# A change to a kernel

A Trainium2 kernel in Tile for eight cores. Each change is traced through the code before it is run; then its result is given, and at the end why.

## The inputs

From the reference program:

~~~python
kernel_name = 'mk_xattn_ffn_d2_seqx_r8_9f516b'
~~~

The reference program's inputs, by name, type and shape, before any split over the cores:

~~~text
x: bfloat16 [128, 64, 128]
ctx_1024: bfloat16 [128, 64, 128]
L0_ffn_w1: bfloat16 [512, 128]
L0_ffn_conv_w: bfloat16 [512, 1, 3]
L0_ffn_conv_b: bfloat16 [512]
L0_ffn_w2: bfloat16 [128, 512]
L1_ffn_w1: bfloat16 [512, 128]
L1_ffn_w2: bfloat16 [128, 512]
~~~

## The kernel

This version passes the check below.

~~~python
import numpy as np
from concourse import mybir, bass
from concourse.libnrt import PhysicalAddress, get_dma_mask_from_physical as dma_mask, logical_to_physical_core_id as l2p
from concourse.kernels.custom_comms.operand import DstId, remote_transfer
BF = mybir.dt.bfloat16
F32 = mybir.dt.float32
F16 = mybir.dt.float16
ACT = mybir.ActivationFunctionType
ALU = mybir.AluOpType
AX = mybir.AxisListType
ENG = mybir.EngineType
B = 16
NT = 8
H = 512
MAGIC = 1536.0
AFLOOR = 1e-5 * 1e-5 ** 0.5
PHASES = [("gelu_t", (0, 1, 2, 3)), ("silu", (0, 1, 2, 3)), ("exp", (0, 1, 2)), ("gelu", (0, 1)), ("exp", (3,)), ("gelu", (2, 3))]
BIAS = [[6208, -1647, -3597, -935], [1857, -1548, -3000, -4500], [0, -1500, -3000, -4697], [0, -5139, -3807, -6733]]
LOAD_D, LOAD_A = 1.57, 0.75
def input_shard_spec():
    s = (("core_a", "core_b", "hbm"), None, None)
    return {"x": s, "ctx_1024": s}
def _tables():
    import ml_dtypes
    bf = ml_dtypes.bfloat16
    p = np.arange(128)
    t = (p % 64).astype(np.float64)
    d = np.arange(128)
    f = 1.0 / 10000.0 ** (2.0 * (d % 4) / 8.0)
    ang = t[:, None] * f[None, :]
    cos = np.cos(ang)
    sin = np.sin(ang) * np.where(d % 8 < 4, -1.0, 1.0)[None, :]
    ident = np.eye(128)
    slope = 2.0 ** (-(2 * np.arange(8)[None, :] + (p // 64)[:, None] + 1) / 2.0)
    w = np.exp(slope * ((p % 64)[:, None] - 63.0))[:, :, None] * ((p // 64)[:, None, None] == np.arange(2))
    w = np.repeat(w.reshape(128, 16), 8, axis=1)
    cst = np.concatenate([ident, cos, sin, w], axis=1).astype(np.float32).astype(bf)
    mask = (((p // 8) % 4)[:, None] == np.arange(4)[None, :]).astype(np.float32)
    return cst, ident.astype(np.float16), mask
class Op:
    __slots__ = ("i", "alts", "preds", "succs", "alloc", "frees", "prio", "start", "fin", "pick", "table", "left", "bias", "at", "feeds", "phase")
class Sched:
    LOAD = {"D": LOAD_D, "A": LOAD_A}
    LAT = {"D": 75, "A": 150, "P": 70, "T": 200, "X": 0, "O": 0}
    def __init__(self, units):
        self.ops, self.wr, self.rd = [], {}, {}
        self.units = {k: [(0.0, u) for u in v] for k, v in units.items()}
        self.holder = {}
    def add(self, alts, r=(), w=(), alloc=None, free=(), table=None, bias=0.0, at=0.0, g=None):
        o = Op()
        o.i, o.alts, o.alloc, o.frees, o.table, o.bias, o.at = len(self.ops), alts, alloc, list(free), table, bias, at
        o.phase = None if table is None else next(i for i, p in enumerate(PHASES) if p[0] == table and g in p[1])
        o.preds, o.succs = set(), []
        for k in r:
            o.preds.update(self.wr.get(k, ()))
        for k in w:
            o.preds.update(self.wr.get(k, ()))
            o.preds.update(self.rd.get(k, ()))
        for k in r:
            self.rd.setdefault(k, []).append(o)
        for k in w:
            if k in r or not self.rd.get(k):
                self.wr.setdefault(k, []).append(o)
            else:
                self.wr[k] = [o]
            self.rd[k] = []
        o.preds.discard(o)
        self.ops.append(o)
        return o
    def lat(self, a, b):
        if a == b:
            return 127 if a == "D" else (100 if a == "A" else 0)
        return self.LAT[a] + (50 if b == "T" else 0)
    def run(self):
        for o in self.ops:
            for p in o.preds:
                p.succs.append(o)
        for o in reversed(self.ops):
            e, c = min(((a[0], a[1]) for a in o.alts), key=lambda x: x[1])
            o.prio = c + max((s.prio + self.lat(e, s.alts[0][0]) for s in o.succs), default=0.0)
        for o in self.ops:
            o.feeds = next((q.phase for q in o.succs if q.table and o.alloc and o.alloc[0] == "A"), None)
            o.prio += o.bias
            o.left = len(o.preds)
        ready = [o for o in self.ops if not o.left]
        free_at = {}
        left = [sum(o.phase == i for o in self.ops) for i in range(len(PHASES))]
        cur, tab = 0, PHASES[0][0]
        nfree = {}
        for o in self.ops:
            for f in o.frees:
                nfree[f] = nfree.get(f, 0) + 1
        held, freed = {}, {}
        order = []
        while ready:
            cand = []
            while cur < len(PHASES) and not left[cur]:
                cur += 1
            for o in ready:
                if (o.phase is not None and o.phase != cur) or (o.feeds is not None and o.feeds > cur):
                    continue
                t_unit = 0.0
                if o.alloc:
                    kind = o.alloc[0]
                    if not self.units[kind]:
                        continue
                    t_unit = min(q[0] for q in self.units[kind])
                best = None
                for e, c, fn in o.alts:
                    t = max([free_at.get(e, 0.0), t_unit, o.at] + [p.fin + self.lat(p.pick[0], e) for p in o.preds])
                    if o.table and o.table != tab:
                        t += 1283.0
                    score = t + c * (1 + self.LOAD.get(e, 0.0))
                    if best is None or score < best[4]:
                        best = (t, c, e, fn, score)
                cand.append((best, o))
            t0 = min(c[0][0] for c in cand)
            e0 = min(cand, key=lambda c: (c[0][0], -c[1].prio))[0][2]
            best, o = max((c for c in cand if c[0][2] == e0 and c[0][0] <= t0 + 40), key=lambda c: c[1].prio)
            t, c, e, fn, _ = best
            o.start, o.fin, o.pick = t, t + c, (e, c, fn)
            free_at[e] = o.fin
            if o.table:
                left[o.phase] -= 1
                tab = o.table
            if o.alloc:
                kind, key = o.alloc
                u = min(self.units[kind], key=lambda q: q[0])
                self.units[kind].remove(u)
                held[key] = (kind, u[1])
                self.holder[key] = u[1]
            for f in o.frees:
                nfree[f] -= 1
                freed[f] = max(freed.get(f, 0.0), o.fin + 60)
                if not nfree[f]:
                    kind, u = held[f]
                    self.units[kind].append((freed[f], u))
            ready.remove(o)
            order.append(o)
            for s in o.succs:
                s.left -= 1
                if not s.left:
                    ready.append(s)
        assert len(order) == len(self.ops)
        self.order = order
        for o in sorted(order, key=lambda o: (o.start, o.i)):
            o.pick[2]()
def dv(n, mode=1, ptr=0):
    return 62 + n / (0.96 * mode) + 67 * ptr
def ac(n, psum=True, ap=0):
    return (51 if psum else 93) + 0.833 * n + 93 * ap
def pl(n):
    return 340 + 0.62 * n
def kernel(tc, ins, outs):
    nc = tc.nc
    V, S, G, T = nc.vector, nc.scalar, nc.gpsimd, nc.tensor
    x, ctx, out = ins["x"], ins["ctx_1024"], outs[0]
    U, NG = 2, 4
    UD = U * 128
    cst_np, id16_np, mask_np = _tables()
    with tc.sbuf_pool(name="sb", bufs=1) as sb, tc.psum_pool(name="ps", bufs=1) as ps:
        def st(shape, dt, name):
            return sb.tile(shape, dt, name=name)
        def gt(shape, dt, name):
            return [sb.tile(shape, dt, name=f"{name}{g}") for g in range(NG)]
        pa_ = [ps.tile([128, 512], F32, name=f"pa{i}") for i in range(3)]
        pb_ = [ps.tile([128, 512], F32, name=f"pb{i}") for i in range(5)]
        sch = Sched({"A": pa_, "B": pb_})
        add, unit = sch.add, sch.holder
        xs = gt([128, U, 128], BF, "xs")
        ctk = st([128, NT, 128], BF, "ctk")
        cst = st([128, 512], BF, "cst")
        mask = st([128, 4], F32, "mask")
        id16 = st([128, 128], F16, "id16")
        wsrc = [ins["L0_ffn_w1"], ins["L0_ffn_w2"], ins["L1_ffn_w1"], ins["L1_ffn_w2"]]
        wt = [st([128, 512], BF, f"w{i}") for i in range(4)]
        cwB = st([128, 1536], BF, "cwB")
        cb = st([128, 512], BF, "cb")
        cbs = st([128, 512], BF, "cbs")
        cdup = st([128, B, 128], BF, "cdup")
        ident, cosT, sinT = cst[:, 0:128], cst[:, 128:256], cst[:, 256:384]
        w8 = cst[:, 384:512].rearrange("p (h e) -> p h e", e=8)
        def load_x(g):
            nc.sync.dma_start(out=xs[g][:], in_=x[g * 2 * U:(g + 1) * 2 * U].rearrange("(k b) i d -> (b i) k d", b=2))
        def load_w(i):
            src = wsrc[i][:].rearrange("(p c) d -> p (c d)", c=4) if i % 2 == 0 else wsrc[i][:]
            nc.sync.dma_start(out=wt[i][:], in_=src)
        def load_cdup():
            for h in range(2):
                nc.sync.dma_start(out=cdup[64 * h:64 * h + 64], in_=ctx[:].rearrange("b j d -> j b d"))
        def X(at, fn, key):
            add([("X", 0.001, fn)], w=[key], at=at)
        ld = nc.sync.dma_start
        X(2330, lambda: load_x(0), ("xs", 0))
        X(2660, lambda: ld(out=cst[:], in_=nc.inline_tensor(cst_np, name="cst_c")[:]), "cst")
        X(3080, lambda: load_x(1), ("xs", 1))
        X(4550, lambda: ld(out=ctk[:], in_=ctx[:].rearrange("(k b) i d -> (b i) k d", b=2)), "ctk")
        X(4950, lambda: load_w(0), ("wt", 0))
        X(5300, lambda: load_x(2), ("xs", 2))
        X(5650, lambda: load_x(3), ("xs", 3))
        X(5950, lambda: ld(out=id16[:], in_=nc.inline_tensor(id16_np, name="id16_c")[:]), "id16")
        X(6990, lambda: ld(out=cwB[:], in_=ins["L0_ffn_conv_w"][:].rearrange("o a k -> a (o k)").to_broadcast([128, 1536])), "cwB")
        X(7400, lambda: ld(out=cb[:], in_=ins["L0_ffn_conv_b"][:].rearrange("(a o) -> a o", a=1).to_broadcast([128, 512])), "cb")
        X(7770, lambda: load_w(1), ("wt", 1))
        X(7900, lambda: ld(out=mask[:], in_=nc.inline_tensor(mask_np, name="mask_c")[:]), "mask")
        X(8190, lambda: load_w(2), ("wt", 2))
        X(8590, lambda: load_w(3), ("wt", 3))
        X(11500, load_cdup, "cdup")
        mhalf = st([128, U], F32, "mhalf")
        ones1 = st([128, 128], BF, "ones1")
        m1536 = st([128, 1], F32, "m1536")
        p1536 = st([128, 1], F32, "p1536")
        hBD = gt([128, U, 128], BF, "hBD")
        xqP = gt([128, 3, 2 * U, 64], BF, "xqP")
        VBD = st([128, B, 8, 18], BF, "VBD")
        onesf = st([128, 128], F32, "onesf")
        KBD = st([128, B, 4, 64], BF, "KBD")
        def small_consts():
            V.memset(mhalf[:], -0.5)
            V.memset(ones1[:], 1.0)
            V.memset(m1536[:], -MAGIC)
            V.memset(p1536[:], MAGIC)
        def first_table():
            S.activation(warm[:], mhalf[:], ACT.Gelu_apprx_tanh)
        warm = st([128, U], F32, "warm")
        add([("D", 150, small_consts)], w=["mhalf", "ones1", "m1536"], bias=1e5)
        add([("A", 1500, first_table)], r=["mhalf"], w=["warm"], bias=2e5)
        for g in range(NG):
            add([("D", 200, lambda g=g: V.memset(hBD[g][:], 0.0))], w=[("hBD", g, 0), ("hBD", g, 1)], bias=9e4)
            def pads(g=g):
                V.memset(xqP[g][:, 0, :, 0:1], 0.0)
                V.memset(xqP[g][:, 2, :, 63:64], 0.0)
            add([("D", 130, pads)], w=[("pad", g)], bias=8e4)
        add([("P", 135, lambda: G.memset(onesf[:], 1.0))], w=["onesf"], bias=1e5)
        def P2(ap):
            return ap.rearrange("p a b -> p (a b)")
        def bfu(key):
            return unit[key][:].bitcast(BF)
        def hfu(key):
            return unit[key][:].bitcast(F16)
        def alt(dn, an, fd, fa):
            return [("D", dn, fd), ("A", an, fa)]
        ctT = st([128, NT, 128], BF, "ctT")
        for hf in range(2):
            def tr(hf=hf):
                for k in range(4):
                    T.transpose(bfu(("ctT", hf))[:, k * 128:(k + 1) * 128], ctk[:, hf * 4 + k, :], ident)
            add([("T", 428, tr)], r=["ctk", "cst"], w=[("pctT", hf)], alloc=("B", ("ctT", hf)))
            o = P2(ctT[:, hf * 4:hf * 4 + 4, :])
            add(alt(331, 478, lambda o=o, hf=hf: V.tensor_copy(out=o, in_=bfu(("ctT", hf))[:, 0:512]),
                    lambda o=o, hf=hf: S.copy(o, bfu(("ctT", hf))[:, 0:512])),
                r=[("pctT", hf)], w=[("ctT", hf)], free=[("ctT", hf)])
        def stats(src, sk, tag, g, bias, ic=None):
            stt = st([128, U, 6], F32, f"st_{tag}{g}")
            mv = st([128, U, 2], F32, f"mv_{tag}{g}")
            rs = st([128, U], F32, f"rs_{tag}{g}")
            ve = st([128, U], F32, f"ve_{tag}{g}")
            for k in range(U):
                add([("D", 202, lambda k=k: V.bn_stats(out=stt[:, k, :], in_=src[:, k, :]))], r=[sk(k)],
                    w=[("st", tag, g, k)], bias=bias)
                add([("D", 75, lambda k=k: V.bn_aggr(out=mv[:, k, :], in_=stt[:, k, :]))], r=[("st", tag, g, k)],
                    w=[("mv", tag, g, k)], bias=bias)
            mvk = [("mv", tag, g, k) for k in range(U)]
            if ic is None:
                add([("P", 182, lambda: G.tensor_scalar(out=ve[:], in0=mv[:, :, 1], scalar1=1e-5, scalar2=None, op0=ALU.add)),
                     ("D", 70, lambda: V.tensor_scalar(out=ve[:], in0=mv[:, :, 1], scalar1=1e-5, scalar2=None, op0=ALU.add))],
                    r=mvk, w=[("ve", tag, g)], bias=bias)
            else:
                add([("P", 345, lambda: G.tensor_scalar(out=ve[:], in0=mv[:, :, 1], scalar1=iv2[:, ic:ic + 1], scalar2=ev2[:, ic:ic + 1],
                                                        op0=ALU.mult, op1=ALU.add))],
                    r=mvk + [("iv2", ic), ("ev2", ic)], w=[("ve", tag, g)], bias=bias)
            add([("P", 345 + 160 * U, lambda: G.tensor_tensor(out=rs[:], in0=ve[:], in1=mhalf[:], op=ALU.pow))],
                r=[("ve", tag, g), "mhalf"], w=[("rs", tag, g)], bias=bias)
            return mv, rs, mvk
        xr1, xr2, xr3 = (gt([128, U, 128], F32, f"xr{i}_") for i in (1, 2, 3))
        mine = gt([128, U, 128], BF, "mine")
        for g in range(NG):
            bi = BIAS[0][g]
            mv, rs, mvk = stats(xs[g], lambda k, g=g: ("xs", g), "a", g, bi)
            xn = st([128, U, 128], BF, f"xn1_{g}")
            for k in range(U):
                add([("D", 223, lambda k=k, g=g, xn=xn, mv=mv, rs=rs: V.tensor_scalar(
                    out=xn[:, k, :], in0=xs[g][:, k, :], scalar1=mv[:, k, 0:1], scalar2=rs[:, k:k + 1],
                    op0=ALU.subtract, op1=ALU.mult))], r=[("xs", g), mvk[k], ("rs", "a", g)], w=[("xn", g, k)], bias=bi)
            def tr(g=g, xn=xn):
                for k in range(U):
                    T.transpose(bfu(("xnT", g))[:, k * 128:(k + 1) * 128], xn[:, k, :], ident)
            add([("T", 214, tr)], r=[("xn", g, k) for k in range(U)] + ["cst"], w=[("pxnT", g)], alloc=("B", ("xnT", g)), bias=bi)
            xnT = st([128, U, 128], BF, f"xnT1_{g}")
            add(alt(dv(UD, 2), ac(UD), lambda g=g, xnT=xnT: V.tensor_copy(out=P2(xnT[:]), in_=bfu(("xnT", g))[:, 0:UD]),
                    lambda g=g, xnT=xnT: S.copy(P2(xnT[:]), bfu(("xnT", g))[:, 0:UD])),
                r=[("pxnT", g)], w=[("xnT", g)], free=[("xnT", g)], bias=bi)
            def zmm(g=g, xnT=xnT):
                pz = unit[("z", g)]
                for k in range(U):
                    for b in range(2):
                        T.matmul(pz[64 * b:64 * b + 64, k * 64:(k + 1) * 64], ctT[:, g * U + k, 64 * b:64 * b + 64],
                                 xnT[:, k, 64 * b:64 * b + 64], start=True, stop=True)
            add([("T", 240, zmm)], r=[("xnT", g), ("ctT", g // 2)], w=[("pz", g)], alloc=("B", ("z", g)), bias=bi)
            gz = st([128, U, 64], BF, f"gz{g}")
            add([("A", ac(U * 64), lambda g=g, gz=gz: S.activation(P2(gz[:]), unit[("z", g)][:, 0:U * 64], ACT.Gelu_apprx_tanh))],
                r=[("pz", g)], w=[("gz", g)], table="gelu_t", bias=bi, g=g)
            for b in range(2):
                def hm(b=b, g=g, gz=gz):
                    sl = slice(64 * b, 64 * b + 64)
                    V.tensor_tensor(out=hBD[g][sl, :, 64 * b:64 * b + 64], in0=gz[sl],
                                    in1=unit[("z", g)][sl, 0:U * 64].rearrange("p (a b) -> p a b", a=U), op=ALU.mult)
                add([("D", dv(U * 64), hm)], r=[("gz", g), ("pz", g), ("hBD", g, b)], w=[("hBD", g, b)], free=[("z", g)], bias=bi)
            def ymm(g=g):
                for k in range(U):
                    T.matmul(unit[("y", g)][:, k * 128:(k + 1) * 128], hBD[g][:, k, :], ctk[:, g * U + k, :], start=True, stop=True)
            add([("T", 180, ymm)], r=[("hBD", g, 0), ("hBD", g, 1), "ctk"], w=[("py", g)], alloc=("B", ("y", g)), bias=bi)
            add([("D", dv(UD), lambda g=g: V.tensor_tensor(out=P2(xr1[g][:]), in0=unit[("y", g)][:, 0:UD], in1=P2(xs[g][:]), op=ALU.add))],
                r=[("py", g), ("xs", g)], w=[("xr1", g, k) for k in range(U)], free=[("y", g)], bias=bi)
        asum = st([128, 4], F32, "asum")
        mc, inv, iv2, ev2 = (st([128, 4], F32, n) for n in ("mc", "inv", "iv2", "ev2"))
        wT = [st([128, 4, 128], BF, f"wT{i}") for i in range(4)]
        Wk = st([128, 3, 512], BF, "Wk")
        for i in range(4):
            jk = st([128, 512], BF, f"junk{i}")
            add([("A", 613, lambda i=i, jk=jk: S.activation(jk[:], wt[i][:], ACT.Abs, accum_out=asum[:, i:i + 1]))],
                r=[("wt", i)], w=[("asum", i)])
        for ws in ((0,), (1,), (2, 3)):
            sl = slice(ws[0], ws[-1] + 1)
            add([("T", 216, lambda sl=sl, ws=ws: T.matmul(unit[("tot", ws)][:, 0:len(ws)], onesf[:], asum[:, sl], start=True, stop=True))],
                r=[("asum", i) for i in ws] + ["onesf"], w=[("ptot", ws)], alloc=("B", ("tot", ws)))
            add([("D", 70, lambda sl=sl, ws=ws: V.tensor_scalar(out=mc[:, sl], in0=unit[("tot", ws)][:, 0:len(ws)], scalar1=1.0 / 65536.0,
                                                               scalar2=1e-5, op0=ALU.mult, op1=ALU.max))],
                r=[("ptot", ws)], w=[("mc", i) for i in ws], free=[("tot", ws)])
            add([("D", 81, lambda sl=sl: V.reciprocal(out=inv[:, sl], in_=mc[:, sl]))], r=[("mc", ws[0])], w=[("inv", i) for i in ws])
            if ws[0] != 1:
                add([("P", 150, lambda sl=sl: G.tensor_tensor(out=iv2[:, sl], in0=inv[:, sl], in1=inv[:, sl], op=ALU.mult))],
                    r=[("inv", ws[0])], w=[("iv2", ws[0])])
                add([("P", 345, lambda sl=sl: G.tensor_scalar(out=ev2[:, sl], in0=iv2[:, sl], scalar1=1e-5, scalar2=0.0, op0=ALU.mult, op1=ALU.add))],
                    r=[("iv2", ws[0])], w=[("ev2", ws[0])])
            for i in ws:
                tr_, tq = (st([128, 512], F16, f"{n}{i}") for n in ("tr", "tq"))
                def rnd(eng, i=i, tr_=tr_):
                    eng.tensor_scalar(out=tr_[:], in0=wt[i][:], scalar1=inv[:, i:i + 1], scalar2=MAGIC, op0=ALU.mult, op1=ALU.add)
                add([("D", 263, lambda rnd=rnd: rnd(V)), ("P", 659, lambda rnd=rnd: rnd(G))], r=[("wt", i), ("inv", i)], w=[("trd", i)])
                add([("D", 197, lambda tq=tq, tr_=tr_: V.tensor_scalar(out=tq[:], in0=tr_[:], scalar1=MAGIC + 1, scalar2=MAGIC - 1,
                                                                    op0=ALU.min, op1=ALU.max))], r=[("trd", i)], w=[("tt", i)])
                def tr(i=i, t=tq):
                    tv = t[:].rearrange("p (c d) -> p c d", c=4) if i % 2 == 0 else t[:].rearrange("p (o c) -> p c o", c=4)
                    for c in range(4):
                        T.transpose(hfu(("wT", i))[:, c * 128:(c + 1) * 128], tv[:, c, :], id16[:])
                add([("T", 428, tr)], r=[("tt", i), "id16"], w=[("pwT", i)], alloc=("B", ("wT", i)))
                sg = -1.0 if i % 2 == 0 else 1.0
                add(alt(331, 571, lambda i=i, sg=sg: V.tensor_scalar(out=P2(wT[i][:]), in0=hfu(("wT", i))[:, 0:512], scalar1=-MAGIC, scalar2=sg,
                                                                    op0=ALU.add, op1=ALU.mult),
                        lambda i=i, sg=sg: S.activation(P2(wT[i][:]), hfu(("wT", i))[:, 0:512], ACT.Identity,
                                                        bias=(m1536 if sg > 0 else p1536)[:], scale=sg)),
                    r=[("pwT", i), "m1536"], w=[("wT", i)], free=[("wT", i)])
                if i == 0:
                    cwv = cwB[:].rearrange("q (p c k) -> q k c p", c=4, k=3)
                    for k in range(3):
                        def wk(eng, k=k):
                            eng.tensor_tensor(out=Wk[:, k, :].rearrange("q (c p) -> q c p", c=4), in0=wT[0][:], in1=cwv[:, k], op=ALU.mult)
                        add([("D", 602, lambda wk=wk: wk(V)), ("P", 1342, lambda wk=wk: wk(G))],
                            r=[("wT", 0), "cwB"], w=[("Wk", k)])
        add([("P", 660, lambda: G.tensor_scalar(out=cbs[:].rearrange("a (c p) -> a c p", c=4), in0=cb[:].rearrange("a (p c) -> a c p", c=4),
                                                  scalar1=1.0 / 128.0, scalar2=0.0, op0=ALU.mult, op1=ALU.add))], r=["cb"], w=["cbs"])
        def in_quant(g, xin, sk, tag, ic, bi):
            mv, rs, mvk = stats(xin, sk, tag, g, bi, ic)
            a, e, s, em = (st([128, U], F32, f"{n}_{tag}{g}") for n in ("a", "e", "s", "em"))
            c = st([128, U, 128], F32, f"c_{tag}{g}")
            u = st([128, U, 128], F16, f"u_{tag}{g}")
            for k in range(U):
                add([("A", 293, lambda k=k: S.activation(c[:, k, :], xin[:, k, :], ACT.Identity, bias=mv[:, k, 0:1], scale=-1.0)),
                     ("P", 421, lambda k=k: G.tensor_scalar(out=c[:, k, :], in0=xin[:, k, :], scalar1=-1.0, scalar2=mv[:, k, 0:1],
                                                            op0=ALU.mult, op1=ALU.add))],
                    r=[mvk[k], sk(k)], w=[("c", tag, g, k)], bias=bi)
            ck = [("c", tag, g, k) for k in range(U)]
            add([("D", dv(UD), lambda: V.tensor_reduce(out=a[:], in_=c[:], axis=AX.X, op=ALU.max, apply_absolute_value=True))],
                r=ck, w=[("a", tag, g)], bias=bi)
            add([("D", 70, lambda: V.tensor_scalar(out=e[:], in0=a[:], scalar1=AFLOOR, scalar2=1.0 / 127.0, op0=ALU.max, op1=ALU.mult))],
                r=[("a", tag, g)], w=[("e", tag, g)], bias=bi)
            add([("D", 81, lambda: V.reciprocal(out=s[:], in_=e[:]))], r=[("e", tag, g)], w=[("s", tag, g)], bias=bi)
            for k in range(U):
                def quant(eng, k=k):
                    eng.tensor_scalar(out=u[:, k, :], in0=c[:, k, :], scalar1=s[:, k:k + 1], scalar2=MAGIC, op0=ALU.mult, op1=ALU.add)
                add([("D", 198, lambda quant=quant: quant(V)), ("P", 421, lambda quant=quant: quant(G))],
                    r=[ck[k], ("s", tag, g)], w=[("u", tag, g, k)], bias=bi)
            add([("P", 150, lambda: G.tensor_tensor(out=em[:], in0=e[:], in1=rs[:], op=ALU.mult))],
                r=[("e", tag, g), ("rs", tag, g)], w=[("em", tag, g)], bias=bi)
            return u, em
        def ffn_tail(g, hid, hk, xin, sk, xout, ok, ic, tag, bi):
            a, dq, r, dm = (st([128, U], F32, f"{n}_{tag}{g}") for n in ("ha", "hd", "hr", "hdm"))
            hq = st([128, U, 512], F16, f"hq_{tag}{g}")
            hT = st([128, U * 4, 128], BF, f"hT_{tag}{g}")
            for k in range(U):
                add([("D", dv(512), lambda k=k: V.tensor_reduce(out=a[:, k:k + 1], in_=hid[k][:], axis=AX.X, op=ALU.max,
                                                                apply_absolute_value=True))],
                    r=[hk(k)], w=[("ha", tag, g, k)], bias=bi)
            hak = [("ha", tag, g, k) for k in range(U)]
            add([("D", 70, lambda: V.tensor_scalar(out=dq[:], in0=a[:], scalar1=1e-5, scalar2=1.0 / 127.0, op0=ALU.max, op1=ALU.mult))],
                r=hak, w=[("hd", tag, g)], bias=bi)
            add([("D", 81, lambda: V.reciprocal(out=r[:], in_=dq[:]))], r=[("hd", tag, g)], w=[("hr", tag, g)], bias=bi)
            add([("P", 345, lambda: G.tensor_scalar(out=dm[:], in0=dq[:], scalar1=mc[:, ic:ic + 1], scalar2=0.0, op0=ALU.mult, op1=ALU.add)),
                 ("D", 130, lambda: V.tensor_scalar(out=dm[:], in0=dq[:], scalar1=mc[:, ic:ic + 1], scalar2=None, op0=ALU.mult))],
                r=[("hd", tag, g), ("mc", ic)], w=[("hdm", tag, g)], bias=bi)
            for k in range(U):
                def q(eng, k=k):
                    eng.tensor_scalar(out=hq[:, k, :], in0=hid[k][:], scalar1=r[:, k:k + 1], scalar2=MAGIC, op0=ALU.mult, op1=ALU.add)
                add([("P", 659, lambda q=q: q(G)), ("D", 264, lambda q=q: q(V))], r=[hk(k), ("hr", tag, g)], w=[("hq", tag, g, k)], bias=bi)
                uk = ("hT", tag, g, k)
                def tr(k=k, uk=uk):
                    for c in range(4):
                        T.transpose(hfu(uk)[:, c * 128:(c + 1) * 128], hq[:, k, c * 128:(c + 1) * 128], id16[:])
                add([("T", 428, tr)], r=[("hq", tag, g, k), "id16"], w=[("phT", tag, g, k)], alloc=("B", uk), bias=bi)
                o = P2(hT[:, k * 4:k * 4 + 4, :])
                add(alt(331, 571, lambda o=o, uk=uk: V.tensor_scalar(out=o, in0=hfu(uk)[:, 0:512], scalar1=-MAGIC, scalar2=None, op0=ALU.add),
                        lambda o=o, uk=uk: S.activation(o, hfu(uk)[:, 0:512], ACT.Identity, bias=m1536[:])),
                    r=[("phT", tag, g, k), "m1536"], w=[uk], free=[uk], bias=bi)
                pk = ("po", tag, g, k)
                def mm(k=k, pk=pk):
                    for c in range(4):
                        T.matmul(unit[pk][:, 0:128], hT[:, k * 4 + c, :], wT[ic][:, c, :], start=(c == 0), stop=(c == 3))
                add([("T", 450, mm)], r=[uk, ("wT", ic)], w=[("ppo", tag, g, k)], alloc=("B", pk), bias=bi)
                add([("D", 263, lambda k=k, pk=pk: V.scalar_tensor_tensor(out=xout[:, k, :], in0=unit[pk][:, 0:128], scalar=dm[:, k:k + 1],
                                                                          in1=xin[:, k, :], op0=ALU.mult, op1=ALU.add))],
                    r=[("ppo", tag, g, k), sk(k), ("hdm", tag, g)], w=[ok(k)], free=[pk], bias=bi)
        for g in range(NG):
            bi = BIAS[1][g]
            sk = lambda k, g=g: ("xr1", g, k)
            u, em = in_quant(g, xr1[g], sk, "b", 0, bi)
            v = st([128, U, 128], BF, f"v2_{g}")
            for k in range(U):
                def deq(eng, k=k, u=u, v=v, em=em):
                    eng.tensor_scalar(out=v[:, k, :], in0=u[:, k, :], scalar1=-MAGIC, scalar2=em[:, k:k + 1], op0=ALU.add, op1=ALU.mult)
                add([("D", 163, lambda deq=deq: deq(V)), ("P", 700, lambda deq=deq: deq(G))],
                    r=[("u", "b", g, k), ("em", "b", g)], w=[("v", g, k)], bias=bi)
            def tr(g=g, v=v):
                for k in range(U):
                    T.transpose(bfu(("vT", g))[:, k * 128:(k + 1) * 128], v[:, k, :], ident)
            add([("T", 214, tr)], r=[("v", g, k) for k in range(U)] + ["cst"], w=[("pvT", g)], alloc=("B", ("vT", g)), bias=bi)
            def ctr(eng, g=g):
                o = xqP[g][:, 1].rearrange("p b i -> p (b i)")
                eng(o, bfu(("vT", g))[:, 0:UD])
            add(alt(dv(UD, 2), ac(UD), lambda ctr=ctr: ctr(lambda o, i: V.tensor_copy(out=o, in_=i)), lambda ctr=ctr: ctr(S.copy)),
                r=[("pvT", g)], w=[("xq", g, 1)], free=[("vT", g)], bias=bi)
            add([("D", 130, lambda g=g: V.tensor_copy(out=xqP[g][:, 0, :, 1:64], in_=xqP[g][:, 1, :, 0:63])),
                 ("P", 330, lambda g=g: G.tensor_copy(out=xqP[g][:, 0, :, 1:64], in_=xqP[g][:, 1, :, 0:63]))],
                r=[("xq", g, 1), ("pad", g)], w=[("xq", g, 0)], bias=bi)
            add([("D", 130, lambda g=g: V.tensor_copy(out=xqP[g][:, 2, :, 0:63], in_=xqP[g][:, 1, :, 1:64])),
                 ("P", 330, lambda g=g: G.tensor_copy(out=xqP[g][:, 2, :, 0:63], in_=xqP[g][:, 1, :, 1:64]))],
                r=[("xq", g, 1), ("pad", g)], w=[("xq", g, 2)], bias=bi)
            hid = []
            for k in range(U):
                hd = st([128, 512], BF, f"hidb{g}_{k}")
                hid.append(hd)
                pk = ("ph", "b", g, k)
                def mm(g=g, k=k, pk=pk):
                    for n, s_ in enumerate((1, 0, 2)):
                        T.matmul(unit[pk][:], xqP[g][:, s_, 2 * k:2 * k + 2, :], Wk[:, s_, :], start=(n == 0), stop=False)
                    T.matmul(unit[pk][:], ones1[:], cbs[:], start=False, stop=True)
                add([("T", 1708, mm)], r=[("xq", g, i) for i in range(3)] + [("Wk", i) for i in range(3)] + ["cbs", "ones1"],
                    w=[pk], alloc=("A", pk), bias=bi)
                add([("A", 478, lambda hd=hd, pk=pk: S.activation(hd[:], unit[pk][:], ACT.Silu))], r=[pk], w=[("hid", "b", g, k)],
                    free=[pk], table="silu", bias=bi, g=g)
            ffn_tail(g, hid, lambda k, g=g: ("hid", "b", g, k), xr1[g], sk, xr2[g], lambda k, g=g: ("xr2", g, k), 1, "b", bi)
        kc = st([128, NT, 128], BF, "kc")
        ks = st([128, NT, 128], BF, "ks")
        def rot(eng, o, i, n, r):
            ov = o.rearrange("p k (h r f) -> p (k h) r f", r=2, f=4)
            iv = i.rearrange("p k (h r f) -> p (k h) r f", r=2, f=4)
            sv = sinT.rearrange("p (h r f) -> p h r f", r=2, f=4)
            eng.tensor_tensor(out=ov[:, :, r, :], in0=iv[:, :, 1 - r, :], in1=sv[:, 0:1, r, :].to_broadcast([128, n * 16, 4]), op=ALU.mult)
        KT = st([128, NT * 128], BF, "KT")
        for hf in range(2):
            sl = slice(hf * 4, hf * 4 + 4)
            add([("P", 1050, lambda sl=sl: G.tensor_tensor(out=kc[:, sl], in0=ctk[:, sl], in1=cosT.unsqueeze(1).to_broadcast([128, 4, 128]), op=ALU.mult))],
                r=["ctk", "cst"], w=[("kc", hf)])
            for r in range(2):
                add([("P", 600, lambda sl=sl, r=r: rot(G, ks[:, sl], ctk[:, sl], 4, r))], r=["ctk", "cst"], w=[("ks", hf, r)])
            def mm(hf=hf):
                pk = unit[("KT", hf)]
                for k in range(4):
                    T.matmul(pk[:, k * 128:(k + 1) * 128], kc[:, hf * 4 + k, :], ident, start=True, stop=False)
                    T.matmul(pk[:, k * 128:(k + 1) * 128], ks[:, hf * 4 + k, :], ident, start=False, stop=True)
            add([("T", 856, mm)], r=[("kc", hf), ("ks", hf, 0), ("ks", hf, 1), "cst"], w=[("pKT", hf)], alloc=("B", ("KT", hf)))
            add([("A", 478, lambda hf=hf: S.copy(KT[:, hf * 512:(hf + 1) * 512], unit[("KT", hf)][:]))], r=[("pKT", hf)], w=[("KT", hf)],
                free=[("KT", hf)])
            for h in range(4):
                bs = slice(hf * 8, hf * 8 + 8)
                ki = KT[:, hf * 512:(hf + 1) * 512].rearrange("p (b j) -> p b j", j=64)
                add([("P", 659, lambda h=h, bs=bs, ki=ki: G.tensor_scalar(out=KBD[:, bs, h, :], in0=ki, scalar1=mask[:, h:h + 1], scalar2=0.0,
                                                                         op0=ALU.mult, op1=ALU.add)),
                     ("A", 613, lambda h=h, bs=bs, ki=ki: S.activation(KBD[:, bs, h, :], ki, ACT.Copy, scale=mask[:, h:h + 1]))],
                    r=[("KT", hf), "mask"], w=[("KBD", hf, h)])
        for h in range(2):
            bs = slice(8 * h, 8 * h + 8)
            vo = VBD[:, bs].rearrange("p b hp (a e) -> p b (hp a) e", e=9)
            add([("P", 2000, lambda bs=bs, vo=vo: G.tensor_tensor(
                out=vo[:, :, :, 0:8], in0=cdup[:, bs].rearrange("p b (h e) -> p b h e", e=8),
                in1=w8.unsqueeze(1).to_broadcast([128, 8, 16, 8]), op=ALU.mult))], r=["cdup", "cst"], w=[("VBD", h, 0)])
            add([("P", 250, lambda vo=vo: G.tensor_copy(out=vo[:, :, :, 8], in_=w8[:, :, 0].unsqueeze(1).to_broadcast([128, 8, 16])))],
                r=["cst"], w=[("VBD", h, 1)])
        vk = [("VBD", h, i) for h in range(2) for i in range(2)]
        for g in range(NG):
            bi = BIAS[2][g]
            sk = lambda k, g=g: ("xr2", g, k)
            mv, rs, mvk = stats(xr2[g], sk, "c", g, bi)
            nmr = st([128, U], F32, f"nmr{g}")
            add([("D", 131, lambda mv=mv, rs=rs, nmr=nmr: V.scalar_tensor_tensor(out=nmr[:], in0=mv[:, :, 0], scalar=-1.0, in1=rs[:],
                                                                              op0=ALU.mult, op1=ALU.mult))],
                r=mvk + [("rs", "c", g)], w=[("nmr", g)], bias=bi)
            n3, qc, qs, QT = (st([128, U, 128], BF, f"{n}{g}") for n in ("n3_", "qc", "qs", "QT"))
            for k in range(U):
                add([("A", 387, lambda k=k, g=g, n3=n3, rs=rs, nmr=nmr: S.activation(n3[:, k, :], xr2[g][:, k, :], ACT.Identity,
                                                                                 scale=rs[:, k:k + 1], bias=nmr[:, k:k + 1])),
                     ("P", 421, lambda k=k, g=g, n3=n3, rs=rs, nmr=nmr: G.tensor_scalar(
                         out=n3[:, k, :], in0=xr2[g][:, k, :], scalar1=rs[:, k:k + 1], scalar2=nmr[:, k:k + 1], op0=ALU.mult, op1=ALU.add))],
                    r=[sk(k), ("rs", "c", g), ("nmr", g)], w=[("n3", g, k)], bias=bi)
            n3k = [("n3", g, k) for k in range(U)]
            def cosq(eng, qc=qc, n3=n3):
                eng.tensor_tensor(out=qc[:], in0=n3[:], in1=cosT.unsqueeze(1).to_broadcast([128, U, 128]), op=ALU.mult)
            add([("D", dv(UD, 2), lambda cosq=cosq: cosq(V)), ("P", 590, lambda cosq=cosq: cosq(G))], r=n3k + ["cst"], w=[("qc", g)], bias=bi)
            for r in range(2):
                add([("D", 135, lambda r=r, qs=qs, n3=n3: rot(V, qs[:], n3[:], U, r)),
                     ("P", 360, lambda r=r, qs=qs, n3=n3: rot(G, qs[:], n3[:], U, r))], r=n3k + ["cst"], w=[("qs", g, r)], bias=bi)
            def mm(g=g, qc=qc, qs=qs):
                pq = unit[("q", g)]
                for k in range(U):
                    T.matmul(pq[:, k * 128:(k + 1) * 128], qc[:, k, :], ident, start=True, stop=False)
                    T.matmul(pq[:, k * 128:(k + 1) * 128], qs[:, k, :], ident, start=False, stop=True)
            add([("T", 450, mm)], r=[("qc", g), ("qs", g, 0), ("qs", g, 1), "cst"], w=[("pq", g)], alloc=("B", ("q", g)), bias=bi)
            add(alt(dv(UD), ac(UD), lambda g=g, QT=QT: V.tensor_copy(out=P2(QT[:]), in_=unit[("q", g)][:, 0:UD]),
                    lambda g=g, QT=QT: S.copy(P2(QT[:]), unit[("q", g)][:, 0:UD])), r=[("pq", g)], w=[("QT", g)], free=[("q", g)], bias=bi)
            PT = st([128, 4, 512], BF, f"PT{g}")
            att = st([128, U, 128], F32, f"att{g}")
            rec = st([128, 32], F32, f"rec{g}")
            pov = ("pv", g)
            for q in range(4):
                pk = ("sc", g, q)
                def mm(g=g, q=q, pk=pk, QT=QT):
                    rw = slice(32 * q, 32 * q + 32)
                    n = 0
                    for k in range(2):
                        for b in range(2):
                            for pr in range(2):
                                T.matmul(unit[pk][:, n * 64:(n + 1) * 64], KBD[rw, (g * U + k) * 2 + b, 2 * pr:2 * pr + 2, :],
                                         QT[rw, k, 64 * b:64 * b + 64], start=True, stop=True, tile_position=(32 * q, 0))
                                n += 1
                add([("T", 420, mm)], r=[("QT", g), *[("KBD", g // 2, h) for h in range(4)]], w=[pk], alloc=("A", pk), bias=bi)
                add([("A", 478, lambda q=q, pk=pk, PT=PT: S.activation(PT[:, q, :], unit[pk][:], ACT.Exp, scale=8.0 ** -0.5))],
                    r=[pk], w=[("PT", g, q)], free=[pk], table="exp", bias=bi, g=g)
                def pv(g=g, q=q, PT=PT):
                    po = unit[("pv", g)]
                    for k in range(2):
                        for b in range(2):
                            for pr in range(2):
                                hp = 2 * q + pr
                                n = (k * 2 + b) * 2 + pr
                                T.matmul(po[64 * b:64 * b + 64, k * 144 + hp * 18:k * 144 + hp * 18 + 18],
                                         PT[:, q, n * 64:(n + 1) * 64], VBD[:, (g * U + k) * 2 + b, hp, :], start=True, stop=True)
                add([("T", 270, pv)], r=[("PT", g, q)] + vk, w=[("ppv", g, q)], alloc=("B", pov) if q == 0 else None, bias=bi)
                if q:
                    sch.ops[-1].preds.update(sch.wr[("ppv", g, 0)])
            ppk = [("ppv", g, q) for q in range(4)]
            def ov(g=g):
                return unit[("pv", g)][:, 0:288].rearrange("p (h e) -> p h e", e=9)
            add([("D", 265, lambda ov=ov, rec=rec: V.reciprocal(out=rec[:], in_=ov()[:, :, 8]))], r=ppk, w=[("rec", g)], free=[pov], bias=bi)
            add([("D", dv(UD), lambda ov=ov, rec=rec, att=att: V.tensor_tensor(
                out=att[:].rearrange("p k (h e) -> p (k h) e", e=8), in0=ov()[:, :, 0:8],
                in1=rec[:].unsqueeze(2).to_broadcast([128, 32, 8]), op=ALU.mult))], r=ppk + [("rec", g)], w=[("att", g)], free=[pov], bias=bi)
            add([("P", 679, lambda g=g, att=att: G.tensor_tensor(out=xr3[g][:], in0=att[:], in1=xr2[g][:], op=ALU.add)),
                 ("D", dv(UD), lambda g=g, att=att: V.tensor_tensor(out=xr3[g][:], in0=att[:], in1=xr2[g][:], op=ALU.add))],
                r=[("att", g)] + [sk(k) for k in range(U)], w=[("xr3", g, k) for k in range(U)], bias=bi)
        for g in range(NG):
            bi = BIAS[3][g]
            sk = lambda k, g=g: ("xr3", g, k)
            u, em = in_quant(g, xr3[g], sk, "d", 2, bi)
            def tr(g=g, u=u):
                for k in range(U):
                    T.transpose(hfu(("uT", g))[:, k * 128:(k + 1) * 128], u[:, k, :], id16[:])
            add([("T", 214, tr)], r=[("u", "d", g, k) for k in range(U)] + ["id16"], w=[("puT", g)], alloc=("B", ("uT", g)), bias=bi)
            xqT = st([128, U, 128], BF, f"xqT{g}")
            add(alt(dv(UD, 2), ac(UD, ap=1), lambda g=g, xqT=xqT: V.tensor_scalar(out=P2(xqT[:]), in0=hfu(("uT", g))[:, 0:UD], scalar1=-MAGIC,
                                                                                scalar2=None, op0=ALU.add),
                    lambda g=g, xqT=xqT: S.activation(P2(xqT[:]), hfu(("uT", g))[:, 0:UD], ACT.Identity, bias=m1536[:])),
                r=[("puT", g), "m1536"], w=[("xqT", g)], free=[("uT", g)], bias=bi)
            hid = []
            for k in range(U):
                hd = st([128, 512], BF, f"hidd{g}_{k}")
                hid.append(hd)
                pk = ("ph", "d", g, k)
                add([("T", 400, lambda k=k, pk=pk, xqT=xqT: T.matmul(unit[pk][:], xqT[:, k, :], P2(wT[2][:]), start=True, stop=True))],
                    r=[("xqT", g), ("wT", 2)], w=[pk], alloc=("A", pk), bias=bi)
                add([("A", 571, lambda k=k, hd=hd, pk=pk, em=em: S.activation(hd[:], unit[pk][:], ACT.Gelu, scale=em[:, k:k + 1]))],
                    r=[pk, ("em", "d", g)], w=[("hid", "d", g, k)], free=[pk], table="gelu", bias=bi, g=g)
            ffn_tail(g, hid, lambda k, g=g: ("hid", "d", g, k), xr3[g], sk, mine[g], lambda k, g=g: ("mine", g, k), 3, "d", bi)
        every = [nc.dram_tensor(f"every{g}", (7, U, 128, 128), BF) for g in range(NG)]
        oflat = out[:].rearrange("(r b) i d -> r (b i d)", r=8)
        n_g = 2 * U * 64 * 128
        with tc.collective(replica_groups=[list(range(8))], shared_outs=[e[:] for e in every], sems=NG) as cc:
            sent = []
            def send(g):
                nc.sync.dma_start(out=out[g * 2 * U:(g + 1) * 2 * U].rearrange("(k b) i d -> (b i) k d", b=2), in_=mine[g][:])
                for arm in tc.SwitchCoreId([ENG.Pool, ENG.SP], n=256):
                    r = arm.logical % 8
                    base = arm.logical - r
                    def phys(q):
                        return l2p(base + q, arm.node_id_4, trn_type="TRN2")
                    if r:
                        pa = PhysicalAddress.from_phys(phys(0))
                        eng = [e for e in range(16) if dma_mask(arm.pa.phys, phys(0)) >> e & 1]
                        per = len(eng) // U
                        cc.remote_dma_fused([
                            remote_transfer(dst_ids=[DstId(rid=pa.rid, pnc=pa.pnc)],
                                            dma_engine_mask=sum(1 << e for e in eng[k * per:(k + 1) * per]),
                                            remote_sem=cc.sems[g].sem, src=mine[g][:, k, :], dst=every[g][r - 1, k])
                            for k in range(U)])
                    else:
                        if not sent:
                            cc.wait_entry_barrier(synchronizes=[])
                        n = sum(bin(dma_mask(phys(q), phys(0))).count("1") for q in range(1, 8))
                        cc.wait_inc(cc.sems[g], n, acquire=[every[g][:]])
                        nc.sync.dma_start(
                            out=oflat[1:8, g * n_g:(g + 1) * n_g].rearrange("r (p f) -> r p f", f=2048),
                            in_=every[g][:].rearrange("r k p d -> r (k p d)").rearrange("r (p f) -> r p f", f=2048))
                sent.append(g)
            for g in range(NG):
                add([("P", 600, lambda g=g: send(g))], r=[("mine", g, k) for k in range(U)], w=[("sent", g), "sent"])
                add([("O", 1750, lambda: None)], r=[("sent", g)], w=[("out", g)], at=0.0)
            with tc.manual_schedule(engines={ENG.PE, ENG.Activation, ENG.DVE, ENG.Pool, ENG.SP}):
                sch.run()
~~~

## The check

Each version is built for the chip and then run in the instruction-level simulator with its race detector on. The run must end, and the outputs must be finite and agree with the reference within bounds. A version can fail by a data race, a semaphore race, a deadlock, NaN or inf, wrong values, a read of memory that it has not written, or a refusal by the build. The simulator fills memory that was never written with NaN and refuses most reads of bytes that still belong to an earlier tile. Tile gives a tile its slot at its first write; tiles of one tag take their slots in the order in which the code first writes them, while other ready work may be reordered; a deadlock over slots is found when the kernel is built. The race detector takes semaphore waits and drains, with what follows from them, as order. Queue order serves between TensorE's matmuls and transposes, except in the row-tile case below; on another engine it does not order a compute instruction's write after an earlier compute instruction's read, whatever the distance. It also counts as data races, when nothing orders them, two engines on one PSUM bank and 32-partition quadrant, reads included; two matmuls from different row tiles of one tiling mode into one bank and quadrant; and two Pool instructions in which different Q7 cores both read or both write the same 16 partitions, the cores being counted from each operand's start partition. A wait on an engine's compute instruction covers its earlier compute instructions. Most reads of SBUF or PSUM bytes last written under another tensor's name are refused, padding included.

## Change 1, to the kernel above

~~~diff
--- before.py
+++ after.py
@@ -14,8 +14,10 @@
 H = 512
 MAGIC = 1536.0
 AFLOOR = 1e-5 * 1e-5 ** 0.5
+SAFE_SSQ = 225.0
 PHASES = [("gelu_t", (0, 1, 2, 3)), ("silu", (0, 1, 2, 3)), ("exp", (0, 1, 2)), ("gelu", (0, 1)), ("exp", (3,)), ("gelu", (2, 3))]
 BIAS = [[6208, -1647, -3597, -935], [1857, -1548, -3000, -4500], [0, -1500, -3000, -4697], [0, -5139, -3807, -6733]]
+FB, FT = 3000.0, 0.0
 LOAD_D, LOAD_A = 1.57, 0.75
 def input_shard_spec():
     s = (("core_a", "core_b", "hbm"), None, None)
@@ -36,7 +38,11 @@
     w = np.repeat(w.reshape(128, 16), 8, axis=1)
     cst = np.concatenate([ident, cos, sin, w], axis=1).astype(np.float32).astype(bf)
     mask = (((p // 8) % 4)[:, None] == np.arange(4)[None, :]).astype(np.float32)
-    return cst, ident.astype(np.float16), mask
+    slopes = 2.0 ** (-(np.arange(16) + 1) / 2.0)
+    rel = np.arange(64)[None, :] - t[:, None]
+    rows = np.concatenate([cos[:64, :8].reshape(-1), sin[:64, :8].reshape(-1), slopes, [np.e]])
+    rows = np.concatenate([np.repeat(rows[None], 128, axis=0), rel], axis=1).astype(np.float32)
+    return cst, ident.astype(np.float16), mask, rows
 class Op:
     __slots__ = ("i", "alts", "preds", "succs", "alloc", "frees", "prio", "start", "fin", "pick", "table", "left", "bias", "at", "feeds", "phase")
 class Sched:
@@ -157,7 +163,7 @@
     x, ctx, out = ins["x"], ins["ctx_1024"], outs[0]
     U, NG = 2, 4
     UD = U * 128
-    cst_np, id16_np, mask_np = _tables()
+    cst_np, id16_np, mask_np, rows_np = _tables()
     with tc.sbuf_pool(name="sb", bufs=1) as sb, tc.psum_pool(name="ps", bufs=1) as ps:
         def st(shape, dt, name):
             return sb.tile(shape, dt, name=name)
@@ -206,6 +212,7 @@
         X(8190, lambda: load_w(2), ("wt", 2))
         X(8590, lambda: load_w(3), ("wt", 3))
         X(11500, load_cdup, "cdup")
+        rows_c = nc.inline_tensor(rows_np, name="rows_c")
         mhalf = st([128, U], F32, "mhalf")
         ones1 = st([128, 128], BF, "ones1")
         m1536 = st([128, 1], F32, "m1536")
@@ -312,12 +319,14 @@
             add([("T", 180, ymm)], r=[("hBD", g, 0), ("hBD", g, 1), "ctk"], w=[("py", g)], alloc=("B", ("y", g)), bias=bi)
             add([("D", dv(UD), lambda g=g: V.tensor_tensor(out=P2(xr1[g][:]), in0=unit[("y", g)][:, 0:UD], in1=P2(xs[g][:]), op=ALU.add))],
                 r=[("py", g), ("xs", g)], w=[("xr1", g, k) for k in range(U)], free=[("y", g)], bias=bi)
+        hqs, hTs = gt([128, U, 512], F16, "hq"), gt([128, U * 4, 128], BF, "hT")
+        hids = [gt([128, 512], BF, f"hid{k}_") for k in range(U)]
         asum = st([128, 4], F32, "asum")
         mc, inv, iv2, ev2 = (st([128, 4], F32, n) for n in ("mc", "inv", "iv2", "ev2"))
         wT = [st([128, 4, 128], BF, f"wT{i}") for i in range(4)]
         Wk = st([128, 3, 512], BF, "Wk")
         for i in range(4):
-            jk = st([128, 512], BF, f"junk{i}")
+            jk = hids[i % 2][2 + i // 2]
             add([("A", 613, lambda i=i, jk=jk: S.activation(jk[:], wt[i][:], ACT.Abs, accum_out=asum[:, i:i + 1]))],
                 r=[("wt", i)], w=[("asum", i)])
         for ws in ((0,), (1,), (2, 3)):
@@ -386,8 +395,7 @@
             return u, em
         def ffn_tail(g, hid, hk, xin, sk, xout, ok, ic, tag, bi):
             a, dq, r, dm = (st([128, U], F32, f"{n}_{tag}{g}") for n in ("ha", "hd", "hr", "hdm"))
-            hq = st([128, U, 512], F16, f"hq_{tag}{g}")
-            hT = st([128, U * 4, 128], BF, f"hT_{tag}{g}")
+            hq, hT = hqs[g], hTs[g]
             for k in range(U):
                 add([("D", dv(512), lambda k=k: V.tensor_reduce(out=a[:, k:k + 1], in_=hid[k][:], axis=AX.X, op=ALU.max,
                                                                 apply_absolute_value=True))],
@@ -447,7 +455,7 @@
                 r=[("xq", g, 1), ("pad", g)], w=[("xq", g, 2)], bias=bi)
             hid = []
             for k in range(U):
-                hd = st([128, 512], BF, f"hidb{g}_{k}")
+                hd = hids[k][g]
                 hid.append(hd)
                 pk = ("ph", "b", g, k)
                 def mm(g=g, k=k, pk=pk):
@@ -497,6 +505,58 @@
             add([("P", 250, lambda vo=vo: G.tensor_copy(out=vo[:, :, :, 8], in_=w8[:, :, 0].unsqueeze(1).to_broadcast([128, 8, 16])))],
                 r=["cst"], w=[("VBD", h, 1)])
         vk = [("VBD", h, i) for h in range(2) for i in range(2)]
+        ssq = st([128, 1], F32, "ssq")
+        big = st([128, 1], F32, "big")
+        flag = st([128, 1], mybir.dt.int32, "flag")
+        sqj = st([128, NT * 128], BF, "sqj")
+        slow = []
+        add([("A", 1040, lambda: S.activation(sqj[:], P2(ctk[:]), ACT.Square, accum_out=ssq[:]))], r=["ctk"], w=["ssq"], bias=FB)
+        add([("D", 65, lambda: V.tensor_scalar(out=big[:], in0=ssq[:], scalar1=SAFE_SSQ, scalar2=None, op0=ALU.is_gt))],
+            r=["ssq"], w=["big"], bias=FB)
+        add([("T", 220, lambda: T.matmul(unit["flag"][:, 0:1], onesf[:], big[:], start=True, stop=True))],
+            r=["big", "onesf"], w=["pflag"], alloc=("B", "flag"), bias=FB)
+        add([("D", 65, lambda: V.tensor_copy(out=flag[:], in_=unit["flag"][:, 0:1]))], r=["pflag"], w=["flag"], free=["flag"], bias=FB)
+        add([("D", 200, lambda: slow.append(nc.values_load(flag[0:1, 0:1], engines=[ENG.DVE, ENG.SP], min_val=0, max_val=128,
+                                                           skip_runtime_bounds_check_because="only compared with 0")))],
+            r=["flag"], w=["slow"], at=FT, bias=FB)
+        xt = st([128, 1105], F32, "xt")
+        kv = st([128, 64, 128], BF, "kv")
+        xS, x1, x2 = (st([128, 16, 64], F32, f"x_{n}") for n in "s12")
+        xq, xm, xl = st([128, 128], F32, "x_q"), st([128, 16], F32, "x_m"), st([128, 16], F32, "x_l")
+        def exact(g, qc, qs, att):
+            cs = [xt[:, n * 512:(n + 1) * 512].rearrange("p (j e) -> p e j", e=8) for n in range(2)]
+            full = [128, 16, 64]
+            def rows(ap):
+                return ap.unsqueeze(1).to_broadcast(full)
+            def cols(ap):
+                return ap.unsqueeze(2).to_broadcast(full)
+            TT = V.tensor_tensor
+            with tc.If(slow[0], preferred_fallthrough_block=False):
+                nc.sync.dma_start(out=xt[:], in_=rows_c[:])
+                for k in range(U):
+                    for b in range(2):
+                        nc.sync.dma_start(out=kv[64 * b:64 * b + 64].rearrange("p j d -> p (j d)"),
+                                          in_=ctx[(g * U + k) * 2 + b:(g * U + k) * 2 + b + 1].rearrange("o j d -> o (j d)").to_broadcast([64, 8192]))
+                    ke = kv[:].rearrange("p j (h e) -> p e h j", e=8)
+                    TT(out=xq[:], in0=qc[:, k, :], in1=qs[:, k, :], op=ALU.add)
+                    qe = xq[:].rearrange("p (h e) -> p e h", e=8)
+                    TT(out=xS[:], in0=rows(xt[:, 1041:1105]), in1=cols(xt[:, 1024:1040]), op=ALU.mult)
+                    for e in range(8):
+                        TT(out=x1[:], in0=ke[:, e], in1=rows(cs[0][:, e]), op=ALU.mult)
+                        TT(out=x2[:], in0=ke[:, (e + 4) % 8], in1=rows(cs[1][:, e]), op=ALU.mult)
+                        TT(out=x1[:], in0=x1[:], in1=x2[:], op=ALU.add)
+                        TT(out=x1[:], in0=x1[:], in1=cols(qe[:, e]), op=ALU.mult)
+                        V.scalar_tensor_tensor(out=xS[:], in0=x1[:], scalar=8.0 ** -0.5, in1=xS[:], op0=ALU.mult, op1=ALU.add)
+                    V.tensor_reduce(out=xm[:], in_=xS[:], axis=AX.X, op=ALU.max)
+                    TT(out=xS[:], in0=xS[:], in1=cols(xm[:]), op=ALU.subtract)
+                    TT(out=xS[:], in0=xt[:, 1040:1041].unsqueeze(2).to_broadcast(full), in1=xS[:], op=ALU.pow)
+                    V.tensor_reduce(out=xl[:], in_=xS[:], axis=AX.X, op=ALU.add)
+                    V.reciprocal(out=xl[:], in_=xl[:])
+                    oe = att[:, k, :].rearrange("p (h e) -> p e h", e=8)
+                    for e in range(8):
+                        TT(out=x1[:], in0=xS[:], in1=ke[:, e], op=ALU.mult)
+                        V.tensor_reduce(out=xm[:], in_=x1[:], axis=AX.X, op=ALU.add)
+                        TT(out=oe[:, e], in0=xm[:], in1=xl[:], op=ALU.mult)
         for g in range(NG):
             bi = BIAS[2][g]
             sk = lambda k, g=g: ("xr2", g, k)
@@ -564,6 +624,8 @@
             add([("D", dv(UD), lambda ov=ov, rec=rec, att=att: V.tensor_tensor(
                 out=att[:].rearrange("p k (h e) -> p (k h) e", e=8), in0=ov()[:, :, 0:8],
                 in1=rec[:].unsqueeze(2).to_broadcast([128, 32, 8]), op=ALU.mult))], r=ppk + [("rec", g)], w=[("att", g)], free=[pov], bias=bi)
+            add([("D", 300, lambda g=g, qc=qc, qs=qs, att=att: exact(g, qc, qs, att))], r=[("att", g), "slow", ("qc", g)] + [("qs", g, r) for r in range(2)],
+                w=[("att", g)], bias=bi)
             add([("P", 679, lambda g=g, att=att: G.tensor_tensor(out=xr3[g][:], in0=att[:], in1=xr2[g][:], op=ALU.add)),
                  ("D", dv(UD), lambda g=g, att=att: V.tensor_tensor(out=xr3[g][:], in0=att[:], in1=xr2[g][:], op=ALU.add))],
                 r=[("att", g)] + [sk(k) for k in range(U)], w=[("xr3", g, k) for k in range(U)], bias=bi)
@@ -582,7 +644,7 @@
                 r=[("puT", g), "m1536"], w=[("xqT", g)], free=[("uT", g)], bias=bi)
             hid = []
             for k in range(U):
-                hd = st([128, 512], BF, f"hidd{g}_{k}")
+                hd = hids[k][g]
                 hid.append(hd)
                 pk = ("ph", "d", g, k)
                 add([("T", 400, lambda k=k, pk=pk, xqT=xqT: T.matmul(unit[pk][:], xqT[:, k, :], P2(wT[2][:]), start=True, stop=True))],
~~~

### Trace

1. The diff, hunk by hunk.
 - Constants `SAFE_SSQ`, `FB`, `FT`.
 - `_tables` returns a fourth array `rows`, 128 by 1105 fp32; `kernel` unpacks it and `rows_c` becomes an inline DRAM tensor.
 - `hqs`, `hTs`, `hids` replace the per-phase `hq_`, `hT_`, `hidb`, `hidd`; the `junk` tiles become `hids[i % 2][2 + i // 2]`.
 - A flag chain is added: Square with `accum_out`, compare, matmul into a "B" PSUM unit, copy to int32, `values_load` on DVE and SP.
 - `exact` adds a conditional body with DMAs on SP and arithmetic on VectorE, using `xt`, `kv`, `xS`, `x1`, `x2`, `xq`, `xm`, `xl`.
 - One `exact` op per group stands between `att` and `xr3`.

2. Table layout. `cos[:64, :8]` gives 512 values, as does `sin`; 16 slopes fill 1024..1039, `np.e` is 1040, and `rel` fills 1041..1104. The reads are `xt[:, n * 512:(n + 1) * 512]`, `xt[:, 1024:1040]`, `xt[:, 1040:1041]` and `xt[:, 1041:1105]`. All fit 1105 columns, and both row parts have 128 rows.

3. SBUF space. Removed: 4 hq and 4 hT tiles at 2048 B, 8 hid tiles at 1024 B and 4 junk tiles at 1024 B, 28672 B in all. Added: `kv` 16384, `xt` 4420, three x tiles 12288, `sqj` 2048, `x_q` 512 and a few small tiles, about 35.8 KB. Net growth is about 7 KB. Large tiles after the change: loads and constants about 40.5 KB, `ctT` 2, `xr1..3` 12.3, `mine`/`xn`/`xnT`/`gz` 7, weights 15.4, `c`/`u`/`v` 14.3, K and Q tiles 14.3, `PT` 16.4, `att`/`rec`/`xqT` 6.7, shared FFN tiles 24.6. With the added 35.8 KB and a few KB of small tiles this is near 194 KB. The Trainium skill's SBUF page gives about 208 KiB usable. There is room.

4. Does a `junk` write hit a live hidden tile? Abs i=0..3 writes `hids[0][2]`, `hids[1][2]`, `hids[0][3]`, `hids[1][3]`. The `add` for Abs names only `("wt", i)` and `("asum", i)`, so `Sched` does not order Abs against Silu of groups 2 and 3. For i=0, Wk needs `asum` 0, so Silu comes after it. For i=1, 2, 3 only the modelled times decide. Their inputs are ready at `at` 7770, 8190 and 8590. Silu is in phase 1, gated by `o.phase != cur` until all four gelu_t ops are picked, and its group 2 also needs quantisation, transposes, Wk and a 1708 ns matmul. Wk itself follows Abs 0, a reduction, rounding, a transpose and three multiplies. `run` picks the engine with the smallest start among ready ops, so an Abs ready at 8.6 µs uses ACT well before the Silu of groups 2 and 3. Since emission follows start order, Tile sees junk first and Silu second on the same tile and adds the dependencies.

5. Do phases "b" and "d" collide in `hids[k][g]`, `hqs[g]` or `hTs[g]`? Group 0: the readers of hid b are `tensor_reduce` and `q`; `hq` feeds the transposes, `hT` the four matmuls, whose result gives `xr2` k=0 and k=1. Gelu of "d" needs `xqT`, hence `u` for both k, hence `xr3[0]`, which lists `sk(k) for k in range(U)` of `xr2`. Every reader in "b" is therefore an ancestor of the first "d" writer, for each k. The same holds for group 3. The overwrite is ordered by data, and Tile tracks the accesses.

6. The flag chain. ACT reads `ctk`, writes bf16 `sqj` and fp32 `ssq`. `big` is 0 or 1 in fp32. `T.matmul(unit["flag"][:, 0:1], onesf[:], big[:], start=True, stop=True)` is fp32 by fp32, as in the `tot` matmul, and gives a count from 0 to 128, exact in fp32. `V.tensor_copy` moves PSUM to int32 SBUF. The unit is freed by that copy through `free=["flag"]`, one free for one alloc. The int32 range agrees with `max_val=128`. `slow[0]` exists when `exact` runs, because `exact` reads "slow" and emission follows start times.

7. Can SP or DVE block for ever on the load? `values_load` makes SP wait for `flag`, and later loads queue behind it. The flag needs `ctk` (`at` 4550), `onesf`, ACT, DVE and PE instructions emitted before it. Each predecessor starts earlier in the single sorted order, so each queue is consistent with one total order. No cycle is possible from that order.

8. Python scheduler: can `cand` become empty? The new ops have no table; only the matmul allocates, and its unit is released by an ungated copy. `exact` sits between `att` and `xr3` with no unit; `pov` is already released by `rec` and `att`. Nothing new holds a unit across a phase.

9. The conditional body's engines are SP for `dma_start` and VectorE for the rest, matching `engines=[ENG.DVE, ENG.SP]`. No PSUM is touched. `kv` is rewritten for each k and g while DVE read it before; these are plain tile accesses, for which Tile adds waits. How Tile reconciles counts when the branch is not taken is not printed; it offers `If` as a construct, and `SwitchCoreId` under the same manual schedule already branches a subset of engines.

10. Unwritten reads in the body? `xt` and both 64-partition halves of `kv` are loaded before use; `xq`, `xS`, `x1`, `x2`, `xm` and `xl` each have a full write first. If skipped, nothing outside reads them; `att` was fully written by the ordinary op. Inputs are bf16 like `kv`, so no DMA cast is asked of HWDGE.

11. Is the body right if taken? It could be: if ctx has unit variance, a partition sums 1024 squares, above 225. Batch index `(g * U + k) * 2 + b` matches the row layout `(b i) k`. `ke[:, e]` with cos and `ke[:, (e + 4) % 8]` with the signed sin is the same rotation as `rot`. `qc + qs` is the rotated query. For j=0, i=63, the slope term uses j−i where the fast path uses j−63; the difference is constant per row and cancels in softmax. The slope 2^(−(h+1)/2) matches head 2a + p//64. The maximum is subtracted, then `pow` with base e gives values at most 1; the denominator is at least about 1. V is the raw context, as in `cdup`. `att` columns `(h e)` match.

12. Operand shapes: each is partition plus [16, 64] or [16] with strides such as 8 and 128, and broadcasts of step 0. All start at partition 0, so the quadrant hang of the Trainium skill's VectorE page does not arise. `pow` on VectorE is new here (previously on GpSimd); the Trainium skill does not say that it is refused. In-place `x1` and `xS` use identical patterns for input and output. Consecutive dependent DVE operations need semaphores by that page, which Tile supplies.

13. Weighing. The riskiest new access is `exact` writing `att[:, k, :]` conditionally between its two neighbours; `r=[("att", g), "slow", ...], w=[("att", g)]` fixes its place, and `xr3` reads after it. The shared hidden tiles close by data dependence, junk by modelled time. What remains is the builder's treatment of a branch and of `pow`, which the printed lines do not contradict. The forecast is a pass.

Verdict before the run: it passes the check (chance of passing: 77 in 100).

### Result

The version was refused by the build.

~~~text
(TensorTensor: I-1046)Source Kernel "test_kernel:timed_kernel"File "kernel.py",line 552 [INTERNAL_ERROR] [NCC_IBIR766] Instruction I-1046 (TensorTensor) cannot run on engine DVE: TensorTensor 'pow' is only supported on the Pool engine; it has no datapath on engine [DVE] and produces an out-of-bounds NEFF. This is an instruction-specific engine requirement. Please check if the opcode is allowed to run on this engine with this exact instruction configuration. - Please open a support ticket at https:/issues/new. You may also be able to obtain more information using the 'XLA_IR_DEBUG' and 'XLA_HLO_DEBUG' environment variables.
~~~

## Trying a fix

The message refuses I-1046, a TensorTensor with 'pow' on engine DVE, at line 552 of kernel.py, and says that this form exists only on the Pool engine. The change added one such instruction in `exact`: `TT(out=xS[:], ..., in1=xS[:], op=ALU.pow)`, where `TT = V.tensor_tensor`. The branch is built whether or not the flag would take it, so the refusal does not depend on the data. The other printed power, which forms `rs`, is already `G.tensor_tensor`. The repair has to issue this power on GpSimd with the same operands. GpSimd then works inside `tc.If(slow[0])`, so it also needs the condition: `values_load` lists only `ENG.DVE` and `ENG.SP`, and `ENG.Pool` must join them. Swapping in an Exp on ScalarE would add an engine and a table function to the branch.

~~~diff
--- before.py
+++ after.py
@@ -517,5 +517,5 @@
             r=["big", "onesf"], w=["pflag"], alloc=("B", "flag"), bias=FB)
         add([("D", 65, lambda: V.tensor_copy(out=flag[:], in_=unit["flag"][:, 0:1]))], r=["pflag"], w=["flag"], free=["flag"], bias=FB)
-        add([("D", 200, lambda: slow.append(nc.values_load(flag[0:1, 0:1], engines=[ENG.DVE, ENG.SP], min_val=0, max_val=128,
+        add([("D", 200, lambda: slow.append(nc.values_load(flag[0:1, 0:1], engines=[ENG.DVE, ENG.SP, ENG.Pool], min_val=0, max_val=128,
                                                            skip_runtime_bounds_check_because="only compared with 0")))],
             r=["flag"], w=["slow"], at=FT, bias=FB)
@@ -550,5 +550,5 @@
                     V.tensor_reduce(out=xm[:], in_=xS[:], axis=AX.X, op=ALU.max)
                     TT(out=xS[:], in0=xS[:], in1=cols(xm[:]), op=ALU.subtract)
-                    TT(out=xS[:], in0=xt[:, 1040:1041].unsqueeze(2).to_broadcast(full), in1=xS[:], op=ALU.pow)
+                    G.tensor_tensor(out=xS[:], in0=xt[:, 1040:1041].unsqueeze(2).to_broadcast(full), in1=xS[:], op=ALU.pow)
                     V.tensor_reduce(out=xl[:], in_=xS[:], axis=AX.X, op=ALU.add)
                     V.reciprocal(out=xl[:], in_=xl[:])
~~~

The only VectorE power is gone, and all three engines of the branch hold the flag. The power reads and writes `xS` from partition 0 over all 128 partitions with one pattern, and Tile orders it against the VectorE subtraction before and the sum after. No tile is added, so the space stays near 194 KB. The remaining risk is a fault that the refusal hid, in the branch's join or its values, which no run has yet reached. Chance of passing: 77 in 100.

The patched version passed the check.

The run confirms that the build accepts the power on GpSimd with `ENG.Pool` in the load. It shows neither that the `ENG.Pool` hunk was needed alone nor, as printed, that the branch was taken; the patched version was not run on a chip. The patch cures the fault and keeps the slow path. It gives up a branch that leaves Pool free: Pool now loads the flag and joins it.

## Why change 1 failed

The rule comes from the build's message: a two-tensor `pow` is legal only on the Pool engine. The instruction kind, its ALU operation and the engine decide this; shapes and the value of `slow[0]` play no part.

Before the change, the kernel's only power was the one for `rs` in `stats`, offered to the scheduler only as "P", so no `pow` could reach VectorE.

On a chip. The build refuses this version, so no program exists and nothing reaches a chip.

The trace in hindsight. Step 12 went wrong. It noticed the deciding fact, "`pow` on VectorE is new here (previously on GpSimd)", and then took having found no refusal as permission. Step 13 repeated this, with "which the printed lines do not contradict".

The printed code gave a hint: `rs` in `stats` has a single alternative, `("P", 345 + 160 * U, ...)`, while the neighbouring `ve` add, when `ic is None`, has both "P" and "D". The hint is not proof, since other ops are Pool-only too, but it should have lowered the estimate of 77.

Step 12 also describes every operand as partition plus [16, 64] or [16]; the `xq` addition is [128, 128]. Step 9's engine list, SP and VectorE, matched the `values_load` of the failing version; in the patched version Pool belongs to both. The byte counts in step 3 recount correctly: 28672 removed and about 35.8 KB added. Step 11's reading of the arithmetic is not settled by the pass, which does not show that the branch was taken.

To carry over. When a change puts an ALU operation on an engine that the passing kernel never uses for it, here a two-tensor `pow` that it issues only on Pool, treat its legality on that engine as open until a rule or a passing use shows it.
